# A change to a kernel

A Trainium2 kernel in raw Bass. Each change is traced through the code before it is run; then its result is given, and at the end why.

## The inputs

From the reference program:

~~~python
kernel_name = 'mk_flamingo_gated_d1_seqx_r4_0554d2'
~~~

The reference program's inputs, by name, type and shape:

~~~text
x: float32 [8, 256, 256]
ctx_768: float32 [8, 120, 192]
g_xattn: float32 [1]
g_ffn: float32 [1]
L0_xattn_Wq: float32 [256, 512]
L0_xattn_Wk: float32 [192, 512]
L0_xattn_Wv: float32 [192, 512]
L0_xattn_Wout: float32 [512, 256]
L0_xattn_bout: float32 [256]
L0_ffn_gate_w: float32 [256, 8]
L0_ffn_w_gate: float32 [8, 256, 512]
L0_ffn_w_up: float32 [8, 256, 512]
L0_ffn_w_down: float32 [8, 512, 256]
L0_ffn_ws_gate: float32 [256, 512]
L0_ffn_ws_up: float32 [256, 512]
L0_ffn_ws_down: float32 [512, 256]
~~~

## The kernel

This version passes the check below. Parts that the changes do not touch are left out, as marked.

~~~python
from contextlib import ExitStack
import concourse.bass as bass
from concourse import mybir
F32 = mybir.dt.float32
F32R = mybir.dt.float32r
U32 = mybir.dt.uint32
I32 = mybir.dt.int32
ALU = mybir.AluOpType
ACT = mybir.ActivationFunctionType
AX = mybir.AxisListType
P = 128
HEADS = 8
DH = 64
PAIRS = HEADS // 2
EPS = 1e-5
HI, LO = 0, 1
PASSES = ((HI, HI), (HI, LO), (LO, HI))
def build(nc, x, ctx_in, g_xattn, g_ffn, wq, wk, wv, wo, bout, gate_w, w_gate, w_up, w_down,
          ws_gate, ws_up, ws_down, out):
    B, S, H = x.shape
    _, M, C = ctx_in.shape
# ... lines 22 to 25 left out
    QT = S // P
    MT = INNER // P
    T = B * QT
    SCALE = DH ** -0.5
    N = B * S
    E, _, D = w_gate.shape
    KD = D // P
    TOP = 2
    R = QT * P
    SHARED = N // R
    ROUTED = N * TOP // R + E - 1
    TILES = SHARED + ROUTED
    SLOT_STEPS = 2 + 2 * 4
    LAST_PAIR = TILES // 2 * 2 - 2
    CUTS = SHARED - 2
    RW = H + 2
    IDC, WC = H, H + 1
# ... lines 43 to 45 left out
    xg = nc.dram_tensor("xg", (ROUTED * R, RW), F32, kind="Internal").ap()
    es = ExitStack()
    early = ExitStack()
    with es:
# ... lines 50 to 55 left out
        psum = es.enter_context(nc.psum_tensor("psum", [P, 8, 512], F32))
# ... lines 57 to 59 left out
        GATE, UP = [psum[:, 0], psum[:, 2]], [psum[:, 1], psum[:, 3]]
# ... lines 61 to 65 left out
        xr = [sb(f"xr{k}", [P, T, RW]) for k in range(TOP)]
# ... lines 67 to 74 left out
        logit = sb("logit", [P, T, E])
        ones = sb("ones", [P, P])
        before = sb("before", [P, P])
        first = sb("first", [P, E])
        more = sb("more", [P, E, E])
        count_i = sb("count_i", [P, ROUTED], I32)
        count = sb("count", [P, ROUTED])
        count_r = sb("count_r", [P, E])
        etab = sb("etab", [1, ROUTED + 2], I32)
        pos = sb("pos", [P, TOP, T], U32)
        pad = sb("pad", [P, QT, RW])
        wstage = sb_attn("wstage", [P, 4, 1024])
        crow = sb_attn("crow", [M, B, C])
# ... lines 88 to 101 left out
        kz = sb_attn("kz", [P, 2, PAIRS, 2, M], F32R)
        vz = sb_attn("vz", [M, 2, HEADS, P], F32R)
# ... lines 104 to 109 left out
        rows = sb_attn("rows", [P, T, H])
# ... lines 111 to 114 left out
        tx = [sb(f"tx{n}", [P, 2, KT, R], F32R) for n in range(2)]
        meta = sb("meta", [P, 2, QT, 2])
        hid = sb("hid", [P, 2, 2 * R])
        hs = [sb(f"hs{h}", [P, 2, KD // 2, R], F32R) for h in range(2)]
        ys = sb("ys", [P, 2, QT, H])
        small = [sb_attn(f"small{n}", [P, T]) for n in range(6)]
        score = sb_attn("score", [P, T, E])
        shift = sb_attn("shift", [P, T, E])
        sel = [sb_attn(f"sel{k}", [P, T, E]) for k in range(TOP)]
        mask = sb_attn("mask", [P, T, E])
        inside = sb_attn("inside", [P, T, E])
        total = sb_attn("total", [P, T, E])
        cum = [sb_attn(f"cum{n}", [P, T, E]) for n in range(2)]
        slot = sb_attn("slot", [P, T, E])
        picked = [sb_attn(f"picked{k}", [P, T, E]) for k in range(TOP)]
# ... lines 130 to 136 left out
        equal = sb_attn("equal", [P, T, E])
        rest = sb_attn("rest", [P, T, E])
# ... lines 139 to 147 left out
        zero_ready = sem("zero_ready")
# ... lines 149 to 180 left out
        s_slots = sem("s_slots")
        x_loaded = [sem(f"x_loaded{n}") for n in range(2)]
        s_added = sem("s_added")
        pad_ready, id_ready = sem("pad_ready"), sem("id_ready")
# ... lines 185 to 189 left out
        l_done, l_ready = sem("l_done"), sem("l_ready")
        route_step = sem("route_step")
        shifted, expd = sem("shifted"), sem("expd")
# ... lines 193 to 195 left out
        tx_done, tx_hi, tx_lo = sem("tx_done"), sem("tx_hi"), sem("tx_lo")
        gu_done, silu_ready, h_ready = sem("gu_done"), sem("silu_ready"), sem("h_ready")
        h_hi, h_lo = sem("h_hi"), sem("h_lo")
# ... lines 199 to 202 left out
        def f32(ap):
            return ap.bitcast(F32)
        def flat(ap):
            return ap.rearrange("p a b -> p (a b)")
# ... lines 207 to 214 left out
        def expert(eng, t):
            return eng.value_load(etab[0:1, bass.ds(t - SHARED, 1)], min_val=0, max_val=E - 1)
        def over_tiles(eng, step, routed_from_here=None):
            def peeled(t):
                step(t, t % 2, lambda d: t + d >= SHARED)
            peeled(0)
            peeled(1)
            with eng.Fori(1, SHARED // 2 - 1) as u:
# ... lines 223 to 226 left out
            peeled(SHARED - 2)
            peeled(SHARED - 1)
            over_routed(eng, step)
        def over_routed(eng, step):
            with eng.Fori(SHARED // 2, LAST_PAIR // 2) as u:
# ... lines 232 to 237 left out
        def has(n):
            return not isinstance(n, int) or 0 <= n < B
        def is_last(b):
            return isinstance(b, int) and b == B
        def over_batches(eng, step, before_last=None):
            step(0)
            step(1)
            with eng.Fori(2, B - 2) as b:
                step(b)
            for b in range(B - 2, B + 1):
                if b == B and before_last:
                    before_last()
                step(b)
        def exists(t):
            return not isinstance(t, int) or t < TILES
        block = es.enter_context(nc.Block())
        @block.sync
        def _(sp):
            def load_expert(sp, e):
                gate, up, down = (w_gate[e], w_up[e], w_down[e]) if e < E else (ws_gate, ws_up, ws_down)
                for n, w in enumerate((gate, up)):
                    sp.dma_start(raw[:, e, n * KT * D:(n + 1) * KT * D].rearrange("p (k d) -> p k d", d=D),
                                 w.rearrange("(k p) d -> p k d", p=P)).then_inc(s_raw[e], 16)
                sp.dma_start(raw[:, e, GW:RAW].rearrange("p (m h) -> p m h", h=H),
                             down.rearrange("(m p) h -> p m h", p=P)).then_inc(s_raw[e], 16)
            x_rows = x.rearrange("b (j p) h -> p (b j) h", p=P)
            sp.dma_start(rows[:, 0:QT], x_rows[:, 0:QT]).then_inc(s_x0, 16)
            def load_matrix(n, w, k):
                part = w.shape[0] // k
                sp.dma_start(wstage[0:part, n].rearrange("p (k n) -> p k n", k=k),
                             w.rearrange("(k p) n -> p k n", k=k)).then_inc(s_w[n], 16)
            load_matrix(0, wq, KT)
            sp.dma_start(crow[:], ctx_in.rearrange("b m c -> m b c")).then_inc(s_c, 16)
            load_matrix(1, wk, CT)
            sp.dma_start(rows[:, QT:T], x_rows[:, QT:T]).then_inc(s_x, 16)
            load_matrix(2, wv, CT)
            load_matrix(3, wo, MT)
            sp.dma_start(gw_raw[:], gate_w.rearrange("(k p) e -> p k e", p=P)).then_inc(s_gw, 16)
            for e in range(E, EARLY - 1, -1):
                load_expert(sp, e)
            sp.wait_ge(pad_ready, 2)
            with sp.Fori(0, ROUTED) as t:
                sp.dma_start(xg[bass.ds(t * R, R)].rearrange("(j p) c -> p j c", p=P), pad[:]).then_inc(s_pad, 16)
            sp.dma_start(out[N:N + R].rearrange("(j p) h -> p j h", p=P), pad[:, :, 0:H]).then_inc(s_zero, 16)
            def store_rows(b):
                sp.wait_ge(y_added, b + 1)
                sp.dma_start(out[bass.ds(b * S, S)].rearrange("(j p) h -> p j h", p=P),
                             rows[:, bass.ds(b * QT, QT)]).then_inc(s_rows, 16)
            def shared_rows(t):
                sp.dma_start(xin[:, t % 2, :, 0:H], xr[0][:, t * QT:(t + 1) * QT, 0:H]).then_inc(x_loaded[t % 2], 16)
            def residual(t):
                sp.dma_start(ys[:, t % 2], out[t * R:(t + 1) * R].rearrange("(j q) h -> q j h", q=P)) \
                    .then_inc(s_res[t % 2], 16)
            def slot_rows(start, p):
                sp.dma_start(xin[:, p], xg[bass.ds(start, R)].rearrange("(j q) c -> q j c", q=P)) \
                    .then_inc(x_loaded[p], 16)
            with sp.Fori(0, B - 1) as b:
                store_rows(b)
            sp.wait_ge(k_done, B)
            for t in range(2):
                sp.wait_ge(row0_ready, t + 1)
                shared_rows(t)
            store_rows(B - 1)
# ... lines 301 to 307 stand in the diff
                    shared_rows(t + 2)
                if t + 1 < SHARED:
                    if t >= 1:
                        sp.wait_ge(s_stored[(t + 1) % 2], 16 * ((t + 1) // 2))
                    residual(t + 1)
                for e in later.get(t, ()):
# ... lines 314 to 326 stand in the diff
                    if not isinstance(t, int):
                        start = sp.snap(start)
                    sp.wait_ge(tx_done, t + 1)
                    sp.sem_inc(sp_passed, 1)
                    sp.wait_ge(meta_ready, t - (SHARED - 1))
                    slot_rows(start, p)
            over_routed(sp, refill)
            sp.wait_ge(s_added, 16 * QT * ROUTED)
        @block.gpsimd
        def _(pool):
            nc.gpsimd.memset(ident[:], 0.0).then_inc(const_ready, 1)
            nc.gpsimd.memset(half[:], -0.5).then_inc(const_ready, 1)
            pool.wait_ge(const_ready, 2)
            nc.gpsimd.affine_select(out=ident[:], in_=ident[:], compare_op=ALU.not_equal, fill=1.0,
                                    base=0, pattern=[[-1, P]], channel_multiplier=1).then_inc(ident_ready, 1)
# ... lines 342 to 356 stand in the diff
            def prepare(n):
                pool.wait_ge(stat_ready, n + 1)
                pool.sem_inc(var_passed, 1)
                nc.gpsimd.tensor_scalar(vare[:], mv[:, :, 1], EPS, None, ALU.add).then_inc(rstd_step, 1)
                pool.wait_ge(rstd_step, n + 1)
                nc.gpsimd.tensor_tensor(rstd[:], vare[:], half[:], ALU.pow).then_inc(rstd_ready, 1)
            def prepare2(n):
                pool.wait_ge(stat2_ready, n + 1)
                pool.sem_inc(pool_passed, 1)
                nc.gpsimd.tensor_scalar(vare2[:], mv2[:, :, 1], EPS, None, ALU.add).then_inc(rstd2_step, 1)
                pool.wait_ge(rstd2_step, n + 1)
                nc.gpsimd.tensor_tensor(rstd2[:], vare2[:], half[:], ALU.pow).then_inc(rstd2_ready, 1)
            def keep_rows(n):
                pool.wait_ge(xn2_ready, n + 1)
                nc.gpsimd.tensor_copy(xr[1][:, bass.ds(n * QT, QT), 0:H], xn2[:]).then_inc(row1_ready, 1)
            def normalise(b, j):
                pool.wait_ge(rden_ready, QT * b + j + 1)
                nc.gpsimd.tensor_tensor(prob[:, j], prob[:, j], rden[:, j].unsqueeze(2).to_broadcast([P, HEADS, M]),
                                        ALU.mult).then_inc(norm_ready, 1)
            def add_bias(b):
                pool.wait_ge(xn_ready, b + 1)
                r = rows[:, bass.ds(b * QT, QT)]
                nc.gpsimd.tensor_tensor(r, r, bias[:].unsqueeze(1).to_broadcast([P, QT, H]),
                                        ALU.add).then_inc(biased, 1)
            def step(b):
                if has(b - 2):
                    prepare2(b - 2)
                if has(b + 1):
                    context(b + 1)
                if has(b):
                    normalise(b, 0)
                if has(b - 2):
                    keep_rows(b - 2)
                if has(b + 2):
                    prepare(b + 2)
                if has(b):
# ... lines 393 to 400 stand in the diff
            nc.gpsimd.iota(count_i[:], pattern=[[1, ROUTED]], base=0, channel_multiplier=0).then_inc(const_ready, 1)
            pool.wait_ge(const_ready, 6)
            nc.gpsimd.affine_select(out=more[:], in_=more[:], compare_op=ALU.is_gt, fill=0.0, base=0,
                                    pattern=[[-1, E], [1, E]], channel_multiplier=0).then_inc(const_ready, 1)
            nc.gpsimd.affine_select(out=before[:], in_=before[:], compare_op=ALU.is_gt, fill=0.0, base=0,
                                    pattern=[[1, P]], channel_multiplier=-1).then_inc(const_ready, 1)
            prepare(1)
            pool.wait_ge(s_b, 16)
            pool.wait_ge(tanh_ready, 1)
            nc.gpsimd.tensor_scalar(bias[:], bias[:], tg[:, 0:1], None, ALU.mult).then_inc(bias_ready, 1)
            pool.wait_ge(bias_ready, 1)
            over_batches(pool, step)
            split_low_shared = [group_raw(E, g) for g in range(4)]
            for g in (1, 2):
                pool.wait_ge(w_hi[g], 1)
                nc.gpsimd.tensor_tensor(group_split(g, LO), split_low_shared[g], f32(group_split(g, HI)),
                                        ALU.subtract).then_inc(w_lo[g], 1)
            prepare2(B - 1)
            keep_rows(B - 1)
# ... lines 420 to 422 left out
            for n, d in enumerate((1, 2, 4, 8)):
                dst = cum[n % 2]
                nc.gpsimd.tensor_copy(dst[:, 0:d], src[:, 0:d]).then_inc(slot_step, 1)
                nc.gpsimd.tensor_tensor(dst[:, d:T], src[:, d:T], src[:, 0:T - d], ALU.add).then_inc(slot_step, 1)
# ... lines 427 to 432 left out
            pool.wait_ge(id_ready, TOP)
            pool.wait_ge(row0_ready, B)
            pool.wait_ge(row1_ready, B)
            pool.wait_ge(pos_ready, 1)
            pool.wait_ge(s_pad, 16 * ROUTED)
            for j in range(T):
                for k in range(TOP):
                    pool.indirect_dma_start(out=xg, out_offset=bass.IndirectOffsetOnAxis(ap=pos[:, k, j:j + 1], axis=0),
                                            in_=xr[k][:, j, :], in_offset=None).then_inc(s_slots, 16)
            def split_low(number, g, e):
                pool.wait_ge(w_hi[g], number)
                nc.gpsimd.tensor_tensor(group_split(g, LO), group_raw(e, g), f32(group_split(g, HI)),
                                        ALU.subtract).then_inc(w_lo[g], 1)
            def copy_meta(t, p):
                pool.wait_ge(x_loaded[p], (t // 2 + 1) * 16 if isinstance(t, int) else t * 8 + (16 - 8 * p))
                pool.sem_inc(pool_passed, 1)
                nc.gpsimd.tensor_copy(meta[:, p], xin[:, p, :, IDC:RW]).then_inc(meta_ready, 1)
            def tile(t, p, routed):
                if exists(t + 1):
                    e1 = expert(pool, t + 1)
                    split_low(cuts(t + 1, True), 1, e1)
                    split_low(cuts(t + 1, True), 2, e1)
                if isinstance(t, int) or routed(-1):
                    pool.wait_ge(s_added, t * (16 * QT) - 16 * QT * SHARED)
                    pool.sem_inc(pool_passed, 1)
                if exists(t + 1):
                    copy_meta(t + 1, 1 - p)
                pool.wait_ge(y_ready, t + 1)
                pool.sem_inc(pool_passed, 1)
                for j in range(QT):
                    pool.indirect_dma_start(
                        out=out, out_offset=bass.IndirectOffsetOnAxis(ap=meta[:, p, j, 0:1].bitcast(U32), axis=0),
                        in_=ys[:, p, j], in_offset=None, compute_op=ALU.add).then_inc(s_added, 16)
            pool.wait_ge(etab_ready, 1)
# ... lines 467 to 475 stand in the diff
            tile(SHARED, 0, lambda d: d >= 0)
            tile(SHARED + 1, 1, lambda d: True)
            with pool.Fori(SHARED // 2 + 1, LAST_PAIR // 2) as u:
                for p in range(2):
                    tile(u * 2 + p, p, lambda d: True)
            for t in range(LAST_PAIR, TILES):
                tile(t, t % 2, lambda d: True)
        @block.scalar
        def _(act):
            def matrix_high(n):
                w, part = ((wq_s, P), (wk_s, CP), (wv_s, CP), (wo_s, P))[n]
                act.wait_ge(s_w[n], 16)
                nc.scalar.copy(w[:, HI].rearrange("p k n -> p (k n)"), wstage[0:part, n]).then_inc(whi_ready, 1)
            def transposed(n):
                act.wait_ge(xT_done, n + 1)
                nc.scalar.copy(xT[:, HI].rearrange("p k s -> p (k s)"), BC1).then_inc(xT_hi, 1)
            def transposed_context(n):
                act.wait_ge(cT_done, n + 1)
                nc.scalar.copy(cT[:, HI].rearrange("p k s -> p (k s)"), BC1[0:CP, 0:CT * M]).then_inc(cT_hi, 1)
            def projected(n):
                for i, bank in enumerate((BA0, BA1)):
                    act.wait_ge(q_done, 2 * n + i + 1)
                    nc.scalar.mul(qT[:, HI, 2 * i:2 * i + 2].rearrange("p k s -> p (k s)"), bank, SCALE) \
                        .then_inc(q_hi, 1)
            def projected_keys(n):
                act.wait_ge(k_done, n + 1)
                act.wait_ge(zero_ready, 1)
                for a in range(2):
                    r = slice(a * DH, (a + 1) * DH)
                    i = nc.scalar.copy(kz[r, HI, :, a], BB0[r, 0:MT * M].rearrange("p (m k) -> p m k", k=M))
                i.then_inc(k_hi, 1)
            def exp(b, j):
                act.wait_ge(max_ready, QT * b + j + 1)
                sc = SCORES[j][:, :, 0:4 * M].rearrange("p c (h k) -> p c h k", k=M)
                for h in range(HEADS):
                    i = nc.scalar.activation(prob[:, j, h], sc[:, h // 4, h % 4], ACT.Exp, bias=mx[:, j, h:h + 1],
                                             accum_out=den[:, j, h:h + 1])
                i.then_inc(exp_ready, 1)
            def values(b):
                act.wait_ge(v_done, b + 1)
                act.wait_ge(zero_ready, 2)
                v = vz[:, HI].rearrange("p (g a) (c d) -> p g (a c) d", a=2, c=2)[:, :, 0:4:3]
                nc.scalar.copy(v, BE[0:M].rearrange("p (g a d) -> p g a d", g=PAIRS, a=2)).then_inc(v_hi, 1)
            def turned(b):
                for i in range(2):
                    act.wait_ge(p_done, 2 * b + i + 1)
                    nc.scalar.copy(pT[:, HI, 4 * i:4 * i + 4].rearrange("p (c h) s -> p c (h s)", c=2),
                                   TURNED[i][0:M]).then_inc(p_hi, 1)
            def attended(b, i):
                act.wait_ge(o_done, 2 * b + i + 1)
                nc.scalar.copy(oT[:, HI, 2 * i:2 * i + 2].rearrange("p k s -> p (k s)"), (BD, BC0)[i]).then_inc(o_hi, 1)
            def normed(n):
                act.wait_ge(xn2_ready, n + 1)
                nc.scalar.copy(xr[0][:, bass.ds(n * QT, QT), 0:H], xn2[:]).then_inc(row0_ready, 1)
                act.wait_ge(x2_done, n + 1)
                nc.scalar.copy(flat(x2T[:, HI]), BC0).then_inc(x2_hi, 1)
            def split_high(t, g, e):
                nc.scalar.copy(group_split(g, HI), group_raw(e, g)).then_inc(w_hi[g], 1)
            def rows_high(t, p):
                act.wait_ge(tx_done, t + 1)
                nc.scalar.copy(flat(tx[p][:, HI]), TXB).then_inc(tx_hi, 1)
            def step(b):
# ... lines 538 to 550 left out
                if has(b):
                    exp(b, 1)
                    values(b)
                if has(b + 1):
                    projected(b + 1)
                if has(b - 2):
                    normed(b - 2)
                if has(b + 1):
                    projected_keys(b + 1)
            def shared_high():
                act.wait_ge(s_raw[E], 48)
                for g in range(4):
                    split_high(0, g, E)
            matrix_high(0)
            transposed(0)
            matrix_high(1)
            transposed_context(0)
# ... lines 568 to 602 stand in the diff
                if late:
                    rows_high(t + 1, 1 - p)
                if exists(t + 1):
                    silu(t + 1, 0)
                    if e2 is not None:
                        split_high(t + 2, 0, e2)
                    hidden_high(t + 1, 0)
# ... lines 610 to 617 stand in the diff
                    act.wait_ge(s_raw[e], 48)
            over_tiles(act, tile, all_weights)
        @block.vector
        def _(dve):
            def low(dst, src, hi, done):
                nc.vector.tensor_tensor(dst, src, hi, ALU.subtract).then_inc(done, 1)
            def matrix_low(n):
                w, part = ((wq_s, P), (wk_s, CP), (wv_s, CP), (wo_s, P))[n]
                dve.wait_ge(whi_ready, n + 1)
                low(flat(w[:, LO]), wstage[0:part, n], flat(f32(w[:, HI])), wlo_ready)
            def statistics(n):
                for j in range(QT):
                    nc.vector.bn_stats(stats[:, j], rows[:, bass.ds(n * QT + j, 1)].squeeze(1)).then_inc(stat_step, 1)
                dve.wait_ge(stat_step, QT * n + QT)
                dve.sem_inc(stat_passed, 1)
                for j in range(QT):
                    i = nc.vector.bn_aggr(mv[:, j], stats[:, j])
                i.then_inc(stat_ready, 1)
            def layer_norm(n):
# ... lines 637 to 639 left out
                for j in range(QT):
                    i = nc.vector.tensor_scalar(xn[:, j], rows[:, bass.ds(n * QT + j, 1)].squeeze(1), mv[:, j, 0:1],
                                                rstd[:, j:j + 1], ALU.subtract, ALU.mult)
                i.then_inc(xn_ready, 1)
            def transposed(n):
                dve.wait_ge(xT_hi, n + 1)
                low(flat(xT[:, LO]), BC1, flat(f32(xT[:, HI])), xT_lo)
            def transposed_context(n):
                dve.wait_ge(cT_hi, n + 1)
                low(flat(cT[:, LO]), BC1[0:CP, 0:CT * M], flat(f32(cT[:, HI])), cT_lo)
            def projected(n):
                for i, bank in enumerate((BA0, BA1)):
                    dve.wait_ge(q_hi, 2 * n + i + 1)
                    part = slice(2 * i, 2 * i + 2)
                    nc.vector.scalar_tensor_tensor(
                        out=flat(qT[:, LO, part]), in0=bank, scalar=SCALE, in1=flat(f32(qT[:, HI, part])),
                        op0=ALU.mult, op1=ALU.subtract).then_inc(q_lo, 1)
            def projected_keys(n):
                dve.wait_ge(k_hi, n + 1)
                for a in range(2):
                    r = slice(a * DH, (a + 1) * DH)
                    i = nc.vector.tensor_tensor(kz[r, LO, :, a], BB0[r, 0:MT * M].rearrange("p (m k) -> p m k", k=M),
                                                f32(kz[r, HI, :, a]), ALU.subtract)
                i.then_inc(k_lo, 1)
# ... lines 664 to 671 left out
            def values(b):
                dve.wait_ge(v_hi, b + 1)
                v = [vz[:, w].rearrange("p (g a) (c d) -> p g (a c) d", a=2, c=2)[:, :, 0:4:3] for w in (HI, LO)]
                low(v[LO], BE[0:M].rearrange("p (g a d) -> p g a d", g=PAIRS, a=2), f32(v[HI]), v_lo)
            def turned(b):
                for i in range(2):
                    dve.wait_ge(p_hi, 2 * b + i + 1)
                    q = [pT[:, w, 4 * i:4 * i + 4].rearrange("p (c h) s -> p c (h s)", c=2) for w in (HI, LO)]
                    low(q[LO], TURNED[i][0:M], f32(q[HI]), p_lo)
            def attended(b):
                for i, bank in enumerate((BD, BC0)):
                    dve.wait_ge(o_hi, 2 * b + i + 1)
                    part = slice(2 * i, 2 * i + 2)
                    low(flat(oT[:, LO, part]), bank, flat(f32(oT[:, HI, part])), o_lo)
            def add(b):
                dve.wait_ge(y_done, b + 1)
                dve.wait_ge(biased, b + 1)
                r = flat(rows[:, bass.ds(b * QT, QT)])
                nc.vector.scalar_tensor_tensor(out=r, in0=BC1, scalar=tg[:, 0:1], in1=r, op0=ALU.mult,
# ... lines 691 to 701 left out
            def layer_norm2(n):
                dve.wait_ge(stat2_ready, n + 1)
                dve.wait_ge(rstd2_ready, n + 1)
                for j in range(QT):
                    i = nc.vector.tensor_scalar(xn2[:, j], rows[:, bass.ds(n * QT + j, 1)].squeeze(1), mv2[:, j, 0:1],
                                                rstd2[:, j:j + 1], ALU.subtract, ALU.mult)
                i.then_inc(xn2_ready, 1)
            def normed(n):
                dve.wait_ge(x2_hi, n + 1)
                low(flat(x2T[:, LO]), BC0, flat(f32(x2T[:, HI])), x2_lo)
            def logits(n):
                dve.wait_ge(l_done, n + 1)
                nc.vector.tensor_copy(logit[:, bass.ds(n * QT, QT)], BC0[:, 0:QT * E].rearrange("p (j e) -> p j e", e=E)) \
                    .then_inc(l_ready, 1)
            def rows_low(t, p):
                dve.wait_ge(tx_hi, t + 1)
                low(flat(tx[p][:, LO]), TXB, flat(f32(tx[p][:, HI])), tx_lo)
            def split_low(number, g, e):
                dve.wait_ge(w_hi[g], number)
                low(group_split(g, LO), group_raw(e, g), f32(group_split(g, HI)), w_lo[g])
            def step(b):
# ... lines 723 to 741 left out
                if has(b):
                    denominator(b, 1)
                    values(b)
                if has(b + 1):
                    projected(b + 1)
                if has(b - 2):
                    normed(b - 2)
                if has(b + 1):
                    projected_keys(b + 1)
                if has(b + 2):
                    layer_norm(b + 2)
                if has(b - 1):
                    add(b - 1)
                    statistics2(b - 1)
                if has(b - 2):
                    logits(b - 2)
            def shared_low():
                split_low(1, 0, E)
                split_low(1, 3, E)
            dve.wait_ge(s_x0, 16)
            statistics(0)
            layer_norm(0)
            matrix_low(0)
            transposed(0)
# ... lines 766 to 783 stand in the diff
                steps[0] += 1
                i.then_inc(route_step, 1)
                dve.wait_ge(route_step, steps[0])
            V = nc.vector
            s0, s1, s2, s3, s4, s5 = (t[:] for t in small)
            def over_e(ap):
                return ap.unsqueeze(2).to_broadcast([P, T, E])
            dve.wait_ge(l_ready, B)
            then(V.tensor_reduce(s0, logit[:], AX.X, ALU.max))
            V.tensor_tensor(shift[:], logit[:], over_e(s0), ALU.subtract).then_inc(shifted, 1)
            def best(k, src, top):
                then(V.tensor_reduce(top, src[:], AX.X, ALU.max))
                then(V.tensor_tensor(equal[:], src[:], over_e(top), ALU.is_equal))
                then(V.tensor_tensor(equal[:], equal[:], first[:].unsqueeze(1).to_broadcast([P, T, E]), ALU.mult))
                then(V.tensor_reduce(s5, equal[:], AX.X, ALU.max))
                then(V.tensor_tensor(sel[k][:], equal[:], over_e(s5), ALU.is_equal))
            def softmax_and_first_choice():
                dve.wait_ge(const_ready, 8)
                V.tensor_copy(count[:], count_i[:])
                dve.wait_ge(expd, 1)
                then(V.tensor_reduce(s1, score[:], AX.X, ALU.add))
                then(V.reciprocal(s2, s1))
                then(V.tensor_tensor(score[:], score[:], over_e(s2), ALU.mult))
                then(V.tensor_scalar(first[:], count[:, 0:E], -1.0, float(E), ALU.mult, ALU.add))
                V.tensor_scalar(count_r[:], count[:, 0:E], float(R), None, ALU.mult)
                best(0, score, s0)
            def second_choice():
                then(V.scalar_tensor_tensor(out=rest[:], in0=sel[0][:], scalar=-2.0, in1=score[:], op0=ALU.mult,
                                            op1=ALU.add))
                best(1, rest, s1)
                V.tensor_tensor(mask[:], sel[0][:], sel[1][:], ALU.add).then_inc(mask_ready, 1)
            def weights_and_bases():
                then(V.tensor_tensor(s2, s0, s1, ALU.add))
                then(V.tensor_scalar(s3, s2, 1e-20, None, ALU.add))
                then(V.reciprocal(s4, s3))
                then(V.tensor_scalar(s5, s4, tg[:, 1:2], None, ALU.mult))
                V.tensor_tensor(xr[0][:, :, WC], s0, s5, ALU.mult)
                then(V.tensor_tensor(xr[1][:, :, WC], s1, s5, ALU.mult))
                dve.wait_ge(counts_ready, 1)
                then(V.tensor_reduce(tokens_e[:], total[:].rearrange("p t e -> p e t"), AX.X, ALU.add))
                then(V.tensor_tensor(square[:], tokens_e[:].unsqueeze(2).to_broadcast([P, E, E]),
                                     count_r[:].unsqueeze(1).to_broadcast([P, E, E]), ALU.is_gt))
                then(V.tensor_reduce(tiles_e[:], square[:], AX.X, ALU.add))
                then(V.tensor_tensor(square2[:], more[:], tiles_e[:].unsqueeze(1).to_broadcast([P, E, E]), ALU.mult))
                then(V.tensor_reduce(base_e[:], square2[:], AX.X, ALU.add))
                then(V.tensor_scalar(tiles_e[:], base_e[:], float(R), None, ALU.mult))
            def slots():
                dve.wait_ge(slot_step, SLOT_STEPS)
                then(V.tensor_tensor(slot[:], slot[:], tiles_e[:].unsqueeze(1).to_broadcast([P, T, E]), ALU.add))
                for k in range(TOP):
                    i = V.tensor_tensor(picked[k][:], sel[k][:], slot[:], ALU.mult)
                then(i)
                for k in range(TOP):
                    i = V.tensor_reduce(small[k][:], picked[k][:], AX.X, ALU.add)
                then(i)
                V.tensor_copy(pos[:, 0], s0)
                V.tensor_copy(pos[:, 1], s1).then_inc(pos_ready, 1)
            def owners():
                then(V.tensor_tensor(owner[:], base_e[0:1].unsqueeze(1).to_broadcast([1, ROUTED, E]),
                                     count[0:1].unsqueeze(2).to_broadcast([1, ROUTED, E]), ALU.is_gt))
# ... lines 844 to 855 stand in the diff
                for j in range(QT):
                    i = V.scalar_tensor_tensor(out=ys[:, t % 2, j], in0=YB[j], scalar=tg[:, 1:2], in1=ys[:, t % 2, j],
                                               op0=ALU.mult, op1=ALU.add)
                i.then_inc(y_ready, 1)
            def weigh(t, p, routed):
                dve.wait_ge(d_done, t * 2 + 2)
                dve.wait_ge(meta_ready, t - (SHARED - 1))
                if isinstance(t, int) and t - 2 < SHARED:
                    dve.wait_ge(s_stored[p], 16 * (SHARED // 2))
                else:
                    dve.wait_ge(s_added, t * (16 * QT) - 16 * QT * (SHARED + 1))
                for j in range(QT):
                    i = V.tensor_scalar(ys[:, p, j], YB[j], meta[:, p, j, 1:2], None, ALU.mult)
                i.then_inc(y_ready, 1)
            def tile(t, p, routed, between=None):
                e0 = expert(dve, t) if routed(0) else None
                e2 = expert(dve, t + 2) if exists(t + 2) and routed(2) else None
                late = isinstance(t, int) and t == SHARED - 1
                if exists(t + 1) and not late:
# ... lines 875 to 882 stand in the diff
                    rows_low(t + 1, 1 - p)
                if exists(t + 1):
                    hidden(t + 1, 0)
                    if e2 is not None:
                        split_low(cuts(t + 2, True), 0, e2)
                    hidden_low(t + 1, 0)
                if e0 is not None:
# ... lines 890 to 897 stand in the diff
                    pieces[2 * t + 1]()
                if t == SHARED - 3:
                    dve.wait_ge(etab_ready, 1)
                    for e in range(E):
                        dve.wait_ge(s_raw[e], 48)
            tile(SHARED, 0, lambda d: d >= 0)
            tile(SHARED + 1, 1, lambda d: True)
            with dve.Fori(SHARED // 2 + 1, LAST_PAIR // 2) as u:
                for p in range(2):
                    tile(u * 2 + p, p, lambda d: True)
            for t in range(LAST_PAIR, TILES):
                tile(t, t % 2, lambda d: True)
        @block.tensor
        def _(pe):
            pe.wait_ge(ident_ready, 1)
# ... lines 913 to 945 left out
            def projected_keys(n):
                pe.wait_ge(cT_lo, n + 1)
                pe.wait_ge(wlo_ready, 2)
                if has(n - 1):
                    pe.wait_ge(exp_ready, QT * n)
                for m in range(MT):
                    i = product(BB0[:, m * M:(m + 1) * M], lambda a, k: wk_s[:, a, k, m * P:(m + 1) * P],
                                lambda a, k: cT[:, a, k], range(CT))
                i.then_inc(k_done, 1)
            def scores(b):
                pe.wait_ge(q_lo, 2 * b + 2)
                pe.wait_ge(k_lo, b + 1)
                for j in range(QT):
                    for m in range(PAIRS):
                        i = product(SCORES[j][:, m // 2, (m % 2) * 2 * M:(m % 2 + 1) * 2 * M],
                                    lambda a, k: qT[:, a, m, j * P:(j + 1) * P],
                                    lambda a, k: kz[:, a, m].rearrange("p a k -> p (a k)"), (0,))
                    i.then_inc(s_done, 1)
            def values(b):
                if has(b - 1):
                    pe.wait_ge(p_lo, 2 * b)
                pe.wait_ge(wlo_ready, 3)
                product(BE[0:M], lambda a, k: cT[:, a, k], lambda a, k: wv_s[:, a, k], range(CT)) \
                    .then_inc(v_done, 1)
            def turn(b):
                pe.wait_ge(norm_ready, QT * b + QT)
                pe.wait_ge(v_lo, b + 1)
                for i in range(2):
                    if i == 1 and has(b - 1):
                        pe.wait_ge(y_added, b)
                    if i == 1 and has(b - 2):
                        pe.wait_ge(l_ready, b - 1)
# ... lines 978 to 983 left out
            def attend(b):
                for i, bank in enumerate((BD, BC0)):
                    pe.wait_ge(p_lo, 2 * b + i + 1)
                    for g in range(2):
                        h = 4 * i + 2 * g
                        t = product(bank[:, g * S:(g + 1) * S], lambda a, k: vz[:, a, k],
# ... lines 990 to 1014 left out
            def rows_in(t, p):
                pe.wait_ge(x_loaded[p], (t // 2 + 1) * 16 if isinstance(t, int) else t * 8 + (16 - 8 * p))
                if isinstance(t, int) and t == 0:
                    pe.wait_ge(o_lo, 2 * B - 1)
                else:
                    pe.wait_ge(tx_lo, t)
                for k in range(KT):
                    for j in range(QT):
                        i = nc.tensor.transpose(TXB[:, k * R + j * P:k * R + j * P + P], xin[:, p, j, k * P:(k + 1) * P],
                                                ident[:])
                i.then_inc(tx_done, 1)
            def gate_up(t, p, h, routed):
                pe.wait_ge(w_lo[h], cuts(t, routed))
                pe.wait_ge(tx_lo, t + 1)
                if not isinstance(t, int) or t >= 1:
                    pe.wait_ge(h_ready, t * 2 + h - 1)
                for c, bank in ((0, GATE[h]), (1, UP[h])):
                    for m in range(KD // 2):
                        i = product(bank[:, m * R:(m + 1) * R],
                                    lambda a, k: wgu[h][:, a, c * KT + k, m * P:(m + 1) * P],
                                    lambda a, k: tx[p][:, a, k], range(KT))
                i.then_inc(gu_done, 1)
            def step(b):
                if has(b - 1):
                    turn(b - 1)
                if has(b):
                    scores(b)
                if has(b + 1):
                    transposes(b + 1)
                if has(b - 1):
# ... lines 1045 to 1051 stand in the diff
                    projections(b + 1)
                if has(b - 2):
                    transposes2(b - 2)
                if has(b + 1):
                    projected_keys(b + 1)
                if has(b - 1):
                    project_out(b - 1)
                if is_last(b):
                    gate_up(0, 0, 0, False)
                if has(b - 2):
                    logits(b - 2)
            transposes(0)
# ... lines 1064 to 1069 stand in the diff
            logits(B - 1)
            def count_prefixes():
                pe.wait_ge(mask_ready, 1)
                m = mask[:].rearrange("p t e -> p (t e)")
                nc.tensor.matmul(BE[:, 0:T * E], before[:], m, start=True, stop=True)
                nc.tensor.matmul(BE[:, T * E:2 * T * E], ones[:], m, start=True, stop=True).then_inc(prefix_done, 1)
            def down(t, h, routed):
                pe.wait_ge(w_lo[2 + h], cuts(t, routed))
                pe.wait_ge(h_lo, t * 2 + h + 1)
                if h == 0:
                    pe.wait_ge(y_ready, t)
                for j in range(QT):
                    for m in range(KD // 2):
                        for u, (a, c) in enumerate(PASSES):
                            i = nc.tensor.matmul(YB[j], hs[h][:, a, m, j * P:(j + 1) * P], wdn[h][:, c, m],
                                                 start=(h == 0 and m == 0 and u == 0),
                                                 stop=(h == 1 and m == KD // 2 - 1 and u == 2))
                i.then_inc(d_done, 1)
            def tile(t, p, routed):
                late = isinstance(t, int) and t == SHARED - 1
                if exists(t + 1) and not late:
                    rows_in(t + 1, 1 - p)
                if not isinstance(t, int) or t > 0:
                    gate_up(t, p, 1, routed(0))
                down(t, 0, routed(0))
                if isinstance(t, int) and t == 1:
                    count_prefixes()
                if late:
# ... lines 1098 to 1122 left out
~~~

## The check

Each version is built for the chip and then run in the instruction-level simulator with its race detector on. The run must end, and the outputs must be finite and agree with the reference within bounds. A version can fail by a data race, a semaphore race, a deadlock, NaN or inf, wrong values, a read of memory that it has not written, or a refusal by the build. The simulator fills memory that was never written with NaN and refuses most reads of bytes that still belong to an earlier tile.

## Change 1, to the kernel above

~~~diff
--- before.py
+++ after.py
@@ -301,7 +301,7 @@
             sp.wait_ge(s_rows, 16 * B)
             residual(0)
             sp.wait_ge(row0_ready, B)
-            later = {0: (6, 5), 1: (4,), 2: (3, 2), 3: (1, 0)}
+            later = {0: (6, 5), 1: (4,), 2: (3,), 3: (2,), 4: (1,), 5: (0,)}
             for t in range(SHARED):
                 sp.wait_ge(tx_done, t + 1)
                 if t + 2 < SHARED:
@@ -314,13 +314,14 @@
                     if e == 1:
                         sp.wait_ge(etab_ready, 1)
                     load_expert(sp, e)
+                if t == SHARED - 2:
+                    sp.wait_ge(s_slots, 16 * TOP * T)
+                    slot_rows(0, 0)
+                    sp.wait_ge(tx_done, SHARED)
+                    slot_rows(R, 1)
                 sp.wait_ge(y_ready, t + 1)
                 sp.dma_start(out[t * R:(t + 1) * R].rearrange("(j q) h -> q j h", q=P), ys[:, t % 2]) \
                     .then_inc(s_stored[t % 2], 16)
-                if t == SHARED - 2:
-                    sp.wait_ge(s_slots, 16 * TOP * T)
-                    slot_rows(0, 0)
-            slot_rows(R, 1)
             def refill(t, p, routed):
                 if exists(t + 2):
                     start = t * R + (2 * R - N)
@@ -342,15 +343,6 @@
             pool.dma_start(gx[:, 0:1], g_xattn.partition_broadcast(P)).then_inc(s_g, 16)
             pool.dma_start(gx[:, 1:2], g_ffn.partition_broadcast(P)).then_inc(s_g, 16)
             pool.dma_start(bias[:], bout.partition_broadcast(P)).then_inc(s_b, 16)
-            nc.gpsimd.memset(f32(kz[:]), 0.0).then_inc(zero_ready, 1)
-            nc.gpsimd.memset(f32(vz[:]), 0.0).then_inc(zero_ready, 1)
-            nc.gpsimd.memset(pad[:], 0.0).then_inc(pad_ready, 1)
-            pool.wait_ge(pad_ready, 1)
-            nc.gpsimd.iota(pad[:, :, IDC].bitcast(I32), pattern=[[P, QT]], base=N, channel_multiplier=1) \
-                .then_inc(pad_ready, 1)
-            for k in range(TOP):
-                nc.gpsimd.iota(xr[k][:, :, IDC].bitcast(I32), pattern=[[P, T]], base=0, channel_multiplier=1) \
-                    .then_inc(id_ready, 1)
             def context(n):
                 pool.wait_ge(cT_done, n)
                 nc.gpsimd.tensor_copy(cbuf[:], crow[:, bass.ds(n, 1)].squeeze(1)).then_inc(ctx_ready, 1)
@@ -393,8 +385,17 @@
                     normalise(b, 1)
                     add_bias(b)
             prepare(0)
+            nc.gpsimd.memset(f32(kz[:]), 0.0).then_inc(zero_ready, 1)
             pool.wait_ge(s_c, 16)
             context(0)
+            nc.gpsimd.memset(f32(vz[:]), 0.0).then_inc(zero_ready, 1)
+            nc.gpsimd.memset(pad[:], 0.0).then_inc(pad_ready, 1)
+            pool.wait_ge(pad_ready, 1)
+            nc.gpsimd.iota(pad[:, :, IDC].bitcast(I32), pattern=[[P, QT]], base=N, channel_multiplier=1) \
+                .then_inc(pad_ready, 1)
+            for k in range(TOP):
+                nc.gpsimd.iota(xr[k][:, :, IDC].bitcast(I32), pattern=[[P, T]], base=0, channel_multiplier=1) \
+                    .then_inc(id_ready, 1)
             nc.gpsimd.memset(ones[:], 1.0).then_inc(const_ready, 1)
             for t in (more, before):
                 nc.gpsimd.memset(t[:], 1.0).then_inc(const_ready, 1)
@@ -467,9 +468,9 @@
             for e in range(E):
                 pool.wait_ge(s_raw[e], 48)
             e0 = expert(pool, SHARED)
+            copy_meta(SHARED, 0)
             split_low(2, 1, e0)
             split_low(2, 2, e0)
-            copy_meta(SHARED, 0)
             pool.wait_ge(s_zero, 16)
             for n in range(2):
                 pool.wait_ge(s_stored[n], 16 * (SHARED // 2))
@@ -568,35 +569,43 @@
             act.wait_ge(s_g, 32)
             nc.scalar.activation(tg[:], gx[:], ACT.Tanh).then_inc(tanh_ready, 1)
             projected(0)
+            matrix_high(2)
             projected_keys(0)
-            matrix_high(2)
             matrix_high(3)
             act.wait_ge(s_gw, 16)
             nc.scalar.copy(gw_s[:, HI], gw_raw[:]).then_inc(gw_hi, 1)
             over_batches(act, step, shared_high)
-            normed(B - 1)
-            act.wait_ge(shifted, 1)
-            nc.scalar.activation(score[:], shift[:], ACT.Exp).then_inc(expd, 1)
             def silu(t, h):
                 act.wait_ge(gu_done, t * 2 + h + 1)
                 nc.scalar.activation(hid[:, h], GATE[h], ACT.Silu).then_inc(silu_ready, 1)
             def hidden_high(t, h):
                 act.wait_ge(h_ready, t * 2 + h + 1)
                 nc.scalar.copy(flat(hs[h][:, HI]), hid[:, h]).then_inc(h_hi, 1)
+            silu(0, 0)
+            hidden_high(0, 0)
+            silu(0, 1)
+            normed(B - 1)
+            hidden_high(0, 1)
             def tile(t, p, routed):
                 e1 = expert(act, t + 1) if exists(t + 1) and routed(1) else None
                 e2 = expert(act, t + 2) if exists(t + 2) and routed(2) else None
                 late = isinstance(t, int) and t == SHARED - 1
                 if exists(t + 1) and not late:
                     rows_high(t + 1, 1 - p)
-                silu(t, 1)
+                begun = isinstance(t, int) and t == 0
+                if begun:
+                    act.wait_ge(shifted, 1)
+                    nc.scalar.activation(score[:], shift[:], ACT.Exp).then_inc(expd, 1)
+                else:
+                    silu(t, 1)
                 if isinstance(t, int) and t == 1:
                     act.wait_ge(prefix_done, 1)
                     nc.scalar.copy(flat(inside[:]), BE[:, 0:T * E])
                     nc.scalar.copy(flat(total[:]), BE[:, T * E:2 * T * E]).then_inc(counts_ready, 1)
                 if e1 is not None:
                     split_high(t + 1, 1, e1)
-                hidden_high(t, 1)
+                if not begun:
+                    hidden_high(t, 1)
                 if e1 is not None:
                     act.wait_ge(d_done, t * 2 + 1)
                     split_high(t + 1, 2, e1)
@@ -610,8 +619,6 @@
                 if e1 is not None:
                     act.wait_ge(d_done, t * 2 + 2)
                     split_high(t + 1, 3, e1)
-            silu(0, 0)
-            hidden_high(0, 0)
             def all_weights():
                 act.wait_ge(etab_ready, 1)
                 for e in range(E):
@@ -766,18 +773,28 @@
             matrix_low(1)
             transposed_context(0)
             projected(0)
-            projected_keys(0)
             dve.wait_ge(s_x, 16)
             statistics(1)
+            matrix_low(2)
+            projected_keys(0)
             layer_norm(1)
-            matrix_low(2)
             matrix_low(3)
             dve.wait_ge(gw_hi, 1)
             low(gw_s[:, LO], gw_raw[:], f32(gw_s[:, HI]), gw_lo)
             dve.wait_ge(tanh_ready, 1)
+            def hidden(t, h):
+                dve.wait_ge(silu_ready, t * 2 + h + 1)
+                nc.vector.tensor_tensor(hid[:, h], hid[:, h], UP[h], ALU.mult).then_inc(h_ready, 1)
+            def hidden_low(t, h):
+                dve.wait_ge(h_hi, t * 2 + h + 1)
+                low(flat(hs[h][:, LO]), hid[:, h], flat(f32(hs[h][:, HI])), h_lo)
             over_batches(dve, step, shared_low)
             layer_norm2(B - 1)
+            hidden(0, 0)
+            hidden_low(0, 0)
             normed(B - 1)
+            hidden(0, 1)
+            hidden_low(0, 1)
             logits(B - 1)
             steps = [0]
             def then(i):
@@ -844,12 +861,6 @@
                 then(V.tensor_reduce(owner_f[:], owner[:], AX.X, ALU.add))
                 V.tensor_copy(etab[0:1, 0:ROUTED], owner_f[:]).then_inc(etab_ready, 1)
             pieces = (softmax_and_first_choice, second_choice, weights_and_bases, slots, owners)
-            def hidden(t, h):
-                dve.wait_ge(silu_ready, t * 2 + h + 1)
-                V.tensor_tensor(hid[:, h], hid[:, h], UP[h], ALU.mult).then_inc(h_ready, 1)
-            def hidden_low(t, h):
-                dve.wait_ge(h_hi, t * 2 + h + 1)
-                low(flat(hs[h][:, LO]), hid[:, h], flat(f32(hs[h][:, HI])), h_lo)
             def weigh_shared(t):
                 dve.wait_ge(d_done, t * 2 + 2)
                 dve.wait_ge(s_res[t % 2], 16 * (t // 2 + 1))
@@ -875,8 +886,9 @@
                     rows_low(t + 1, 1 - p)
                 if e0 is not None:
                     split_low(cuts(t, True), 3, e0)
-                hidden(t, 1)
-                hidden_low(t, 1)
+                if not isinstance(t, int) or t > 0:
+                    hidden(t, 1)
+                    hidden_low(t, 1)
                 if between:
                     between()
                 if late:
@@ -890,8 +902,6 @@
                     weigh(t, p, routed)
                 else:
                     weigh_shared(t)
-            hidden(0, 0)
-            hidden_low(0, 0)
             for t in range(SHARED):
                 tile(t, t % 2, lambda d: t + d >= SHARED, pieces[2 * t] if 2 * t < len(pieces) else None)
                 if 2 * t + 1 < len(pieces):
@@ -1045,7 +1055,7 @@
                     attend(b - 1)
                 if is_last(b):
                     rows_in(0, 0)
-                if has(b):
+                if has(b) and has(b - 1):
                     values(b)
                 if has(b + 1):
                     context_transposes(b + 1)
@@ -1064,6 +1074,7 @@
             context_transposes(0)
             projections(0)
             projected_keys(0)
+            values(0)
             over_batches(pe, step)
             gate_up(0, 0, 1, False)
             transposes2(B - 1)
~~~

### Trace

1. The hunks in order:
- SP: `later` spreads experts 3 to 0 over t=2..5. `slot_rows(0,0)` and `slot_rows(R,1)` move ahead of the store at t=SHARED-2, with a new wait `tx_done >= SHARED`.
- Pool: memsets of `kz`, `vz`, `pad` and the iotas move after `prepare(0)`/`context(0)`. `copy_meta(SHARED,0)` moves before two `split_low`.
- ACT: `matrix_high(2)` moves before `projected_keys(0)`. Tile 0's silu and `hidden_high` move around `normed(B-1)`; the `shift` exp moves into tile 0.
- DVE: `matrix_low(2)`, `statistics(1)` and `projected_keys(0)` are reordered. `hidden`/`hidden_low` for (0,0) and (0,1) move before `logits(B-1)`.
- PE: `values(0)` moves before the batch loop (bank `BE`).

2. Sizes. R = QT*P = S, so SHARED = B. The prefix loop with d up to 8 and `range(d, T)` suggests T=16; with QT=2 this gives B = SHARED = 8. Expert loads now end at t=5.

3. Can SP and DVE block each other over the experts? DVE waits for all `s_raw[e]` after `tile(5)`, where t == SHARED-3. SP at t=5 needs `tx_done >= 6`, from `rows_in(5)` in PE tile 4, and issues expert 0 before waiting `y_ready >= 6`. The `etab_ready` wait at e==1 now falls at t=4, and `owners` runs as `pieces[4]` in DVE tile 2. No cycle here.

4. Can the new SP waits at t=6 block? `s_slots` needs the Pool scatters, which need `pos_ready` from `slots`, `pieces[3]`, after DVE tile 1. `tx_done >= 8` is `rows_in(7)`, at the head of PE tile 6; its input is `shared_rows(7)`, issued at SP t=5. Nothing there needs the store of t=6. `slot_rows(0,0)` overwrites `xin[:,0]` after `tx_done >= 7`; `slot_rows(R,1)` follows `tx_done >= 8`. Both buffers have been consumed, so this closes.

5. Start of the kernel. ACT `projected_keys(0)` still has `zero_ready >= 1`, and `values` still has `zero_ready >= 2`; the kz memset is before `context(0)` and vz's after it. `prepare(0)` needs only `stat_ready`. PE `values(0)` needs `wlo_ready >= 3`: DVE's `matrix_low(2)` waits `whi_ready >= 3`, and ACT issues `matrix_high(2)` before `projected_keys(0)`. The counts keep the order 0, 1, 2, 3 on both engines. No cycle.

6. Tail handshakes, checking for a deadlock. DVE after the loop: `layer_norm2(7)`, `hidden(0,0)` on `silu_ready >= 1`, `hidden_low(0,0)` on `h_hi >= 1`, `normed(7)` on `x2_hi >= 8`, `hidden(0,1)`, `hidden_low(0,1)`, `logits(7)`. ACT: silu(0,0), hidden_high(0,0), silu(0,1), normed(7), hidden_high(0,1). PE: `gate_up(0,0,1)`, `transposes2(7)`, `logits(7)`, tile 0. Each wait has its producer earlier on the other queue, so the sequence proceeds.

7. What did the old place of `hidden_low(0,0)` also guard? Formerly it came after `logits(B-1)`, whose DVE copy reads `BC0[:, 0:QT * E]` and increments `l_ready`. PE's `down(0,0)` waits `pe.wait_ge(h_lo, t * 2 + h + 1)`, i.e. 1, and then writes `YB[j]`. In the old order `h_lo` = 1 came behind that read; now it comes before `normed(B-1)` and well before the read. The question is whether a `YB` bank is `BC0`; the definitions are left out, so the bank must be derived.

8. Is BC0 in banks 0..3? GATE and UP take exactly those. PE runs `gate_up(0,0,0)` and `gate_up(0,0,1)`, then `transposes2(B-1)`, which fills `BC0` (ACT's `normed` copies `BC0` after `x2_done`). In the passing version ACT reads GATE only after `normed(B-1)`, so BC0 in 0..3 would have destroyed a live gate or up product. BC0 is therefore in 4..7.

9. Is BC0 the TXB bank? `rows_in(0)` waits `o_lo >= 2 * B - 1`, which covers only the first of `(BD, BC0)`, the BD read; the BC0 read is increment 2B. So TXB is not BC0. Is BC0 the BE bank? `values(b)` writes BE right after `attend(b - 1)` with waits on `p_lo` and `wlo_ready`, neither covering the read of attend's BC0. So BE is not BC0 either.

10. Where is YB? During the shared tiles banks 0..3 hold GATE and UP, TXB takes one, and `count_prefixes` writes BE between `down(1,0)` and the second half. BE cannot be a YB bank, because `start=True` would clear bits amid an open accumulation; nor TXB, since `rows_in(2)` has just filled that. Do the two YB[j] share one bank? Each has `start` at h==0, m==0, u==0, and j=1 starts before j=0's h==1 matmuls. The Trainium skill's PSUM page says a second start in one bank and quadrant clears the first group's bits, so j=0 would lose its first half. Two distinct banks are needed, and of 4..7 only two remain beside TXB and BE. One of them is BC0.

11. Is the read ordered by any other line before `down(0,0)`? PE after `logits(B-1)` runs `rows_in(1,1)`: `x_loaded[1] >= 16`, and `tx_lo >= 1`, incremented before this tail. At t=0 `gate_up(t,p,1)` is skipped. `down(0,0)` then waits `w_lo[2]` (Pool, on `w_hi[2]`), `h_lo >= 1` and `y_ready >= 0`. None implies `l_ready` = 8. DVE alone waits `l_ready, B` in the printed tail.

12. Timing by hand: after `x2_lo` = 8, PE does the logits matmuls, about four transposes into TXB, then `down(0,0)`. DVE meanwhile does `hidden(0,1)`, waits on ACT for `h_hi >= 2`, does `hidden_low(0,1)`, and only then copies BC0. The overwrite, with `start`, can easily come first. The PSUM page also says a TensorE write and a VectorE access of one bank and quadrant must be kept apart by a semaphore.

13. Remaining places. `copy_meta(SHARED,0)` keeps its wait `x_loaded[0] >= 80`. The exp of `shift` still waits `shifted`, and `score` is read after `expd`. Expert loads overlay attention buffers whose layout is left out; the loads that move, experts 2 to 0, now come later.

14. Weighing: no deadlock was found. The one fault is the lost order between DVE's read of the last logits in BC0 and PE's `down(0,0)` into the same bank. Wrong routing could follow, but the race detector should meet the unordered pair first. The residual doubt is that the bank names are derived, not printed. The forecast is a data race.

Verdict before the run: it fails with a data race (chance of passing: 10 in 100).

### Result

The version failed with a data race.

~~~text
PsumBankConflict: PSUM bank conflict (core 0): DVE READ(psum) and the earlier PE WRITE(psum) both use PSUM bank 4, partitions 0-31, and nothing orders them: the earlier instruction is PE instruction #1374 and engine DVE is only synchronized with PE instructions through #1364.
Prior Instruction I-3673 :  PE Matmult out=[dt.float32@psum_set+2048:[[4096, 128], [1, 256]]] in=[dt.float32r@wdn0_set+256:[[1024, 128], [1, 256]], dt.float32r@hs0_set+768:[[1024, 128], [1, 128]]] start_tensor_calc=False stop_tensor_calc=False tile_size=(128, 128) tile_position=(0, 0) 
Current Instruction I-2008 : DVE TensorCopy wait:S[l_done]>=8 out=[dt.float32@logit_set+112:[[128, 128], [1, 16]]] in=[dt.float32@psum_set+2048:[[4096, 128], [1, 16]]]  update:S[l_ready]++1
~~~

## Trying a fix

Step 7 found this fault and steps 8 to 12 follow it. The message's bank 4 is BC0: I-2008 is the DVE copy of the last logits, I-3673 a `down` matmul into `YB[j]`. The order has to come from a wait for `l_ready` >= `B` before `down(0,0)`.

~~~diff
--- before.py
+++ after.py
@@ -1090,4 +1090,6 @@
                 if h == 0:
                     pe.wait_ge(y_ready, t)
+                    if isinstance(t, int) and t == 0:
+                        pe.wait_ge(l_ready, B)
                 for j in range(QT):
                     for m in range(KD // 2):
~~~

The DVE copy completes before the first shared `down` writes. No cycle arises: that copy needs `gate_up(0, 0, 1)`, `transposes2(B - 1)` and `logits(B - 1)`, all earlier on PE, plus ACT steps fed by them. `l_ready` ends at `B`, so no later increment disturbs the wait. The moved SP loads and the second `YB` bank remain a risk, since the stopped run never reached the later tiles, but the printed waits seem to cover them. Chance of passing: 82 in 100.

The patched version passed the check.

The run confirms that the added `l_ready` wait cures the fault without a deadlock; the patched version was not run on a chip. `down(0, 0)` now also waits for DVE's `hidden(0, 1)`, `hidden_low(0, 1)` and the copy. "The order has to come from a wait" is too strong: copying the logits before `hidden_low(0, 0)` would order them too. No hunk was tested alone.

## Why change 1 failed

By the PSUM page of the Trainium skill, a TensorE write and a VectorE read at once in one bank and quadrant raise an error and return wrong data; on a chip, a write that simply comes first replaces the logits (not run). Before the change, DVE queue order protected the copy: it preceded the `h_lo` increment for which `down(0, 0)` waits. At t=0 `y_ready` >= 0 adds nothing.

The trace in hindsight. Steps 7 and 11 decided it: the early `h_lo` increment, and no other wait reaching `l_ready` = 8. Steps 8 to 10 derived the shared bank from printed uses, and the message settles it. That `down` could come first is no longer in doubt either: the message lists the PE write as the earlier access. The pass of the patched version agrees with steps 3 to 6, which found no deadlock.

Step 2 is false in quoting "`range(d, T)`": the code has `dst[:, d:T]`. Step 1 is false that the memsets "move after `prepare(0)`/`context(0)`": the `kz` memset stands before `context(0)`, as step 5 says. Step 11's "incremented before this tail" for `tx_lo` holds from the printed code: PE's `gate_up(0, 0, 0, False)` in the last batch step already waits `tx_lo` >= 1.

To carry over. When a semaphore increment moves earlier on its engine's queue, list every instruction that it used to follow and no longer does. Check whether a waiter relied on that order to overwrite what one of them reads, to read or overwrite what one of them writes, or, in PSUM, to access a bank and quadrant that one of them accesses.
